# A change to a kernel

A Trainium2 kernel in raw Bass. Each change is traced through the code before it is run; then its result is given, and at the end why.

## The inputs

From the reference program:

~~~python
kernel_name = 'mk_flamingo_gated_d1_seqx_r4_394ff0'
~~~

The reference program's inputs, by name, type and shape:

~~~text
x: float32 [16, 128, 1024]
ctx_4096: float32 [16, 128, 1024]
g_xattn: float32 [1]
g_ffn: float32 [1]
L0_xattn_weight: float32 [128, 128, 3]
L0_ffn_W_res: float32 [16, 1024]
L0_ffn_W_pre: float32 [4, 1024]
L0_ffn_W_post: float32 [4, 1024]
L0_ffn_H_res_base: float32 [4, 4]
L0_ffn_H_pre_base: float32 [4]
L0_ffn_H_post_base: float32 [4]
L0_ffn_gate: float32 [1]
L0_ffn_W_branch: float32 [256, 256]
~~~

## The kernel

This version passes the check below. Parts that the changes do not touch are left out, as marked.

~~~python
from contextlib import ExitStack
import concourse.bass as bass
from concourse import mybir
F32 = mybir.dt.float32
BF16 = mybir.dt.bfloat16
ALU = mybir.AluOpType
ACT = mybir.ActivationFunctionType
AX = mybir.AxisListType
P = 128
TAPS = 3
DOTS = 2
PARTS = 3
LN_EPS = 1e-5
RMS_EPS = 1.1920929e-07
COS_EPS = 1e-8
SINKHORN_ITERS = 50
SINKHORN_TAU = 0.1
def at(b, k=1, plus=0):
    reg, off = b
    return reg * (2 * k) + (off * k + plus)
def exists(b, n):
    return not isinstance(b[0], int) or 0 <= b[1] < n
def reused(b, depth):
    return not isinstance(b[0], int) or b[1] >= depth
# ... lines 25 to 28 left out
def later(b, d):
    return (b[0], b[1] + d)
def group_of(tap, c):
    return (TAPS * c + tap) // P
def build(nc, x, ctx4, g_xattn, g_ffn, weight, w_res, w_pre, w_post, res_base, pre_base, post_base, gate,
          w_branch, out):
    NB, C, T = x.shape
    NS = pre_base.shape[0]
    DC = T // NS
    NL = NS * NS + 2 * NS
    LP = 32
    NCH = T // P
    H = T // 2
    HS = NS // 2
    MIXT = (NS + 1) * HS - 1
    MIXD = NS * HS + 1
# ... lines 45 to 51 stand in the diff
            return stack.enter_context(nc.sbuf_tensor(name, shape, dt))
        def ps(name, shape, dt=F32):
            return stack.enter_context(nc.psum_tensor(name, shape, dt))
        def sem(name):
            return stack.enter_context(nc.semaphore(name))
        ident = sb("ident", [P, P])
# ... lines 58 to 69 left out
        crow = sb("crow", [P, LP])
        wsum = sb("wsum", [P, LP])
        gt = sb("gt", [P, 8])
        xs = [sb(f"xs{s}", [P, T]) for s in range(2)]
        es = [sb(f"es{s}", [P, T]) for s in range(2)]
        sq = [sb(f"sq{s}", [P, T + 2]) for s in range(2)]
        pr = [sb(f"pr{s}", [P, T + 2]) for s in range(2)]
# ... lines 77 to 87 left out
        eps = sb("eps", [P, 1])
# ... lines 89 to 91 left out
        sdx = sb("sdx", [P, 1])
# ... lines 93 to 96 left out
        bn2 = sb("bn2", [P, NB, 2, 6])
        xt = sb("xt", [P, NCH, P])
        lgs = sb("lgs", [P, P])
        keep = sb("keep", [P, NB + 2, T])
        mv = sb("mv", [P, NB, 2])
        raw = sb("raw", [P, NB, LP])
        ve = sb("ve", [P, NB])
        rstd = sb("rstd", [P, NB])
        rms = sb("rms", [P, NB])
        rs = sb("rs", [P, NB])
        mx = sb("mx", [P, NB, 2])
        logit = sb("logit", [P, NB, NL])
        tmp = sb("tmp", [P, NB, NL])
        z = sb("z", [P, NB, NS, NS])
        zm = sb("zm", [P, NB, NS])
        kk = sb("kk", [P, NB, NS, NS])
        kt = sb("kt", [P, NB, NS, NS])
        ssum = sb("ssum", [P, NB, NS])
        av = sb("av", [P, NB, NS])
        bv = sb("bv", [P, NB, NS])
        ln_ = sb("ln_", [P, NB, NS])
        aij = sb("aij", [P, NB, NS * NS])
        hpp = sb("hpp", [P, NB, 2, NS])
        hsum = sb("hsum", [P, NB, 2])
        bias = sb("bias", [P, NB])
        pbias = sb("pbias", [P, NB])
        coefs = sb("coefs", [P, NB, 32])
        dg = [sb(f"dg{s}", [P, MIXT, P]) for s in range(2)]
        dpre = [sb(f"dpre{s}", [P, NS, P]) for s in range(2)]
        xp = sb("xp", [P, DC])
        xpt = sb("xpt", [P, 2, P])
        ya = sb("ya", [P, NB, DC])
        DM = ps("DM", [P, 2, 512])
        ATT = [ps(f"ATT{k}", [P, 512]) for k in range(TAPS)]
        CV = [ps(f"CV{h}", [P, 512]) for h in range(2)]
        XT = ps("XT", [P, 512])
        DT = DM[:, 0]
        RP = DM[0:NCH * 9, 1, 3 * P:3 * P + P // 2].bitcast(BF16)
# ... lines 135 to 143 stand in the diff
        xin = [sem(f"s_xin{s}") for s in range(2)]
        kept = [sem(f"s_kept{s}") for s in range(2)]
        prod = [sem(f"s_prod{e}") for e in range(2)]
        sink = [sem(f"s_sink{e}") for e in range(2)]
        outd = [sem(f"s_outd{s}") for s in range(2)]
# ... lines 149 to 162 stand in the diff
            return keep[:, bass.ds(at(b, 1, 2), 1), j * DC:(j + 1) * DC].rearrange("p a t -> p (a t)")
        def y_of(b):
            return ya[:, bass.ds(at(b), 1), :].rearrange("p a c -> p (a c)")
        def out_of(b, i, n=1):
            return keep[:, bass.ds(at(b), 1), i * DC:(i + n) * DC].rearrange("p a t -> p (a t)")
        @block.sync
        def _(sp):
            def load_e(b):
                n = ahead(sp, at(b))
                if reused(b, 2):
                    sp.wait_ge(S["sq"], at(b, 1, -1))
                    sp.wait_ge(S["pr"], at(b, 1, -1))
                sp.dma_start(es[b[1] % 2][:], ctx4[bass.ds(n, 1)].rearrange("a c t -> (a c) t")
                             ).then_inc(ein[b[1] % 2], 16)
# ... lines 177 to 184 left out
            def step(u):
                if exists(later(u, 3), NB):
                    load_e(later(u, 3))
                keep_x2(u)
                if exists(later(u, 2), NB):
                    load_x(later(u, 2))
# ... lines 191 to 228 left out
        def _(pool):
# ... lines 230 to 240 left out
            for s in range(2):
                pool.memset(sq[s][:, 0:1], 0.0).then_inc(S["padz"], 1)
                pool.memset(sq[s][:, T + 1:T + 2], 0.0).then_inc(S["padz"], 1)
                pool.memset(pr[s][:, 0:1], 0.0).then_inc(S["padz"], 1)
                pool.memset(pr[s][:, T:T + 2], 0.0).then_inc(S["padz"], 1)
            pool.memset(gs[0][:, 0:1], 0.0).then_inc(S["padz"], 1)
            pool.memset(gs[2][:, T - 1:T], 0.0).then_inc(S["padz"], 1)
# ... lines 248 to 253 left out
                               pattern=[[9, NCH], [3, 3]], channel_multiplier=-1).then_inc(S["pick"], 1)
            pool.memset(fold[:], 0.0).then_inc(S["fld"], 1)
            for g in range(4):
# ... lines 257 to 269 stand in the diff
                if reused(b, 1):
                    pool.wait_ge(S["RP"], at(b))
                pool.tensor_tensor(split[:, :, :, 0], sims[:], one3, ALU.mult).then_inc(S["hi"], 1)
                pool.wait_ge(S["hi"], at(b, 1, 1))
                pool.tensor_tensor(rest[:], sims[:], split[:, :, :, 0], ALU.subtract).then_inc(S["res"], 1)
                pool.wait_ge(S["res"], at(b, 1, 1))
                pool.tensor_tensor(split[:, :, :, 1], rest[:], one3, ALU.mult).then_inc(S["mid"], 1)
# ... lines 277 to 318 stand in the diff
            act.wait_ge(S["ident"], 3)
            act.activation(ident_b[:], ident[:], ACT.Copy).then_inc(S["con"], 1)
            act.wait_ge(S["crs"], 1)
            act.activation(gt[:, 0:2], crow[:, 24:26], ACT.Tanh).then_inc(S["tan"], 1)
            act.activation(gt[:, 4:5], crow[:, 26:27], ACT.Exp, scale=-1.0).then_inc(S["tan"], 1)
            def square(b):
                s = b[1] % 2
                act.wait_ge(ein[s], at((b[0], b[1] // 2 * 2), 8, 16))
                if reused(b, 2):
                    act.wait_ge(S["dots"], at(b, 1, -1))
                act.activation(sq[s][:, 1:T + 1], es[s][:], ACT.Square).then_inc(S["sq"], 1)
            def dots_out(b):
                act.wait_ge(S["dots"], at(b, 1, 1))
                if reused(b, 1):
                    act.wait_ge(S["dT"], at(b))
                act.activation(dsb[:], DT[:, 0:QW + 2], ACT.Copy).then_inc(S["dsb"], 1)
# ... lines 335 to 349 left out
            def sqrt_sims(b):
                act.wait_ge(S["nm"], at(b, 1, 1))
                act.activation(nq[:], nm[:], ACT.Sqrt).then_inc(S["nq"], 1)
            def xt_out(b, h):
                act.wait_ge(S["XT"], at(b, 2, 1 + h))
                if h == 0 and reused(b, 1):
                    act.wait_ge(S["LGP"], at(b))
                act.activation(xt[:, 4 * h:4 * h + 4, :], XT[:].rearrange("p (a c) -> p a c", a=4), ACT.Copy
                               ).then_inc(S["xt"], 1)
            def lgp_out(b):
                act.wait_ge(S["LGP"], at(b, 1, 1))
                act.activation(lgs[:], LGP, ACT.Copy).then_inc(S["lgs"], 1)
            def rr_out(b):
                act.wait_ge(S["RP"], at(b, 1, 1))
                if reused(b, 2):
                    act.wait_ge(S["att"], at(b, 6, -6))
                act.activation(rr[b[1] % 2][:], RP, ACT.Copy).then_inc(S["rr"], 1)
            def lg_out(b):
# ... lines 368 to 406 stand in the diff
                for j in range(NS):
                    act.activation(dpre[b[1] % 2][:, j, :], ident[:], ACT.Copy, scale=coef(b, 20 + j)
                                   ).then_inc(S["dpre"], 1)
            def pre_out(b):
# ... lines 411 to 417 stand in the diff
                act.activation(xpt[:], XT[:, 0:2 * P].rearrange("p (a c) -> p a c", a=2), ACT.Copy
                               ).then_inc(S["xpt"], 1)
            def y_out(b):
                act.wait_ge(S["y"], at(b, 1, 1))
                act.activation(y_of(b), DT[:, 0:DC], ACT.Copy).then_inc(S["ysb"], 1)
            def ystep(b):
                pre_out(b)
                branch_out(b)
                if exists(later(b, 2), NB):
                    pre_diagonals(later(b, 2))
                y_out(b)
            act.wait_ge(S["cpre"], 1)
            pre_diagonals((0, 0))
# ... lines 431 to 449 stand in the diff
                    act.wait_ge(S["mixt"], at(b, HS, -HS))
                for i in range(HS):
                    act.activation(out_of(b, i), x2_of(b, 0), ACT.Identity, bias=coef(b, 24 + i),
                                   scale=coef(b, (NS + 1) * i)).then_inc(S["som"], 1)
            def mix_out(b, n):
# ... lines 455 to 476 stand in the diff
            pe.wait_ge(S["cdma"], 6 * 16)
            pe.matmul(XT[:, 0:27], ones[0:1, :], row[0:1, 0:27], start=True, stop=True).then_inc(S["cro"], 1)
            pe.wait_ge(S["wnat"], 16)
            wv = w_nat[:].rearrange("o (c k) -> o k c", k=TAPS)
            for k in range(TAPS):
                pe.transpose(CV[0][:, k * P:(k + 1) * P], wv[:, k, :], ident[:]).then_inc(S["wgt"], 1)
            def logit_weights():
                pe.wait_ge(S["wl1"], 64)
                pe.wait_ge(S["crs"], 1)
                for j in range(NCH):
                    pe.transpose(XT[:, 64 + j * LP:64 + (j + 1) * LP], wl_nat[:, j * P:(j + 1) * P],
                                 ident[0:LP, 0:LP]).then_inc(S["wlt"], 1)
# ... lines 489 to 493 left out
            def dots(b):
# ... lines 495 to 537 left out
            def x2_turn(b, h):
# ... lines 539 to 544 left out
                elif reused(b, 1):
                    pe.wait_ge(S["raw"], at(b))
# ... lines 547 to 549 left out
                i.then_inc(S["XT"], 1)
            def logits(b):
                pe.wait_ge(S["xt"], at(b, 2, 2))
                for r in range(2):
                    for g in range(4):
                        j = 4 * r + g
                        i = pe.matmul(LGP[32 * g:32 * g + 32, :], wl[:, j, :], xt[:, j, :], start=(r == 0),
                                      stop=(r == 1), tile_position=(0, 32 * g))
                i.then_inc(S["LGP"], 1)
            def logits_turn(b):
                pe.wait_ge(S["lgs"], at(b, 1, 1))
# ... lines 561 to 567 stand in the diff
                        spread(t, 0, k)
                if exists(l, NB):
                    x2_turn(l, 0)
                if exists(n, NB):
                    dots(n)
                if exists(l, NB):
                    x2_turn(l, 1)
                if exists(t, NB):
                    spread(t, 1, 0)
                    conv(t, 0, 0)
                if exists(n, NB):
                    dots_turn(n)
                if exists(t, NB):
                    for k in range(1, TAPS):
                        spread(t, 1, k)
                        conv(t, 0, k)
                if exists(l, NB):
                    logits(l)
                if first(t):
                    logit_weights()
                if exists(t, NB):
                    conv(t, 1, 0)
                    conv(t, 1, 1)
                if exists(n, NB):
                    sims_turn(n)
                if exists(t, NB):
                    conv(t, 1, 2)
                if first(t):
                    logit_weight_sums()
                if exists(l, NB):
                    logits_turn(l)
# ... lines 599 to 603 left out
            steps(pe, step)
            def pre(b):
                s = b[1] % 2
                pe.wait_ge(S["dpre"], at(b, NS, NS))
# ... lines 608 to 614 stand in the diff
                pe.wait_ge(S["pre"], at(b, 1, 1))
                if reused(b, 1):
                    pe.wait_ge(S["xpt"], at(b))
                for r in range(2):
                    i = pe.transpose(XT[:, r * P:(r + 1) * P], xp[:, r * P:(r + 1) * P], ident[:])
                i.then_inc(S["xpT"], 1)
            def branch(b):
                pe.wait_ge(S["xpt"], at(b, 1, 1))
                if reused(b, 1):
                    pe.wait_ge(S["ysb"], at(b))
                for r in range(2):
                    i = pe.matmul(DT[:, 0:DC], xpt[:, r, :], wb[:, r, :], start=(r == 0), stop=(r == 1))
                i.then_inc(S["y"], 1)
            def ystep(b):
                pre_turn(b)
                if exists(later(b, 1), NB):
                    pre(later(b, 1))
                branch(b)
            for s in range(2):
                pe.wait_ge(kept[s], 16 * NB // 2)
# ... lines 635 to 649 stand in the diff
                for j in range(last + 1):
# ... lines 651 to 667 stand in the diff
            for k in range(TAPS):
                edges = [min(c for c in range(C) if group_of(k, c) == g) for g in range(3)] + [C]
                for g in range(3):
                    n = edges[g + 1] - edges[g]
                    dve.tensor_copy(sel[:, :, k, edges[g]:edges[g + 1]],
                                    pick[:, :, g:g + 1].broadcast_to([NCH * 9, NCH, n])
                                    ).then_inc(S["sel"], 1)
            dve.wait_ge(S["cro"], 1)
            dve.tensor_copy(crow[:, 0:27], XT[:, 0:27]).then_inc(S["crs"], 1)
            dve.wait_ge(S["tan"], 2)
            dve.wait_ge(S["wgt"], 3)
            dve.tensor_scalar(wg[:].rearrange("p k o -> p (k o)"), CV[0][:, 0:TAPS * P], gt[:, 0:1], None,
                              ALU.mult).then_inc(S["wgv"], 1)
            dve.tensor_scalar(gt[:, 5:6], gt[:, 4:5], 1.0, None, ALU.add).then_inc(S["tanv"], 1)
# ... lines 682 to 694 left out
            def scale_x(b, h, k):
                s = b[1] % 2
                lo, hi = h * H, (h + 1) * H
# ... lines 698 to 738 left out
            def residual(b, h):
                s = b[1] % 2
                dve.wait_ge(S["conv"], at(b, 6, 3 * h + 3))
                if h == 0 and reused(b, 2):
                    dve.wait_ge(kept[s], at((b[0], b[1] // 2 * 2), 8))
                    dve.wait_ge(S["XT"], at(b, 2, -2))
                dve.tensor_tensor(x2[s][:, h * H:(h + 1) * H], CV[h][:], xs[s][:, h * H:(h + 1) * H], ALU.add
                                  ).then_inc(S["x2"], 1)
            def stats_x2(b, h):
                s = b[1] % 2
# ... lines 749 to 767 stand in the diff
                    cosines(n)
                if exists(t, NB):
                    scale_x(t, 1, 2)
                if first(t):
# ... lines 772 to 877 stand in the diff
                elif j == 1:
                    dve.wait_ge(S["som"], at(b, HS, i + 1))
                else:
                    dve.wait_ge(S["mixd"], at(b, MIXD, HS * (j - 2) + i + 1))
                o = out_of(b, i)
# ... lines 883 to 903 stand in the diff
_OUTS = [((16, 128, 1024), 'float32')]
def kernel(**inputs):
# ... lines 906 to 915 left out
    for i, (shape, dtype) in enumerate(_OUTS):
# ... lines 917 to 922 left out
~~~

## The check

Each version is built for the chip and then run in the instruction-level simulator with its race detector on. The run must end, and the outputs must be finite and agree with the reference within bounds. A version can fail by a data race, a semaphore race, a deadlock, NaN or inf, wrong values, a read of memory that it has not written, or a refusal by the build. The simulator fills memory that was never written with NaN and refuses most reads of bytes that still belong to an earlier tile.

## Change 1, to the kernel above

~~~diff
--- before.py
+++ after.py
@@ -45,7 +45,11 @@
     HB = NB // 2
     halves = (slice(0, HB), slice(HB, NB))
     HALFWAY = SINKHORN_ITERS // 2
+    PA = HALFWAY // (HB - 2)
+    PM = HALFWAY // HB
+    FIRST = HB + 2
     QW = T // 4
+    assert PA * (HB - 2) == HALFWAY - 1 == PM * HB
     assert NS == 4 and C == P and H == 512 and NB % 2 == 0 and DC == 2 * P
     with ExitStack() as stack:
         def sb(name, shape, dt=F32):
@@ -135,9 +139,10 @@
         LGP = XT[:, 0:P]
         LG = XT[:, 0:LP]
         MB = [CV, ATT[0:2]]
+        PB = [ATT[2], DM[:, 1]]
         names = """wlz cdma ident unit pick sel wnat wl1 wlt wlc wgt cro crs tan tanv wgv fld padz con
             sq pr dots dsb dT nm nq inv ww sims hi res mid split RP rr att g sumx mvx ssq sdx rsx ws conv x2
-            bn2 mv XT xt LGP lgs LG raw v1 a1 v2 ch
+            bn2 mv XT xt LGP lgs LG raw ch ve rstd rms rs z kk hpp lnab cmix
             cpre dpre xpm pre xpT xpt y ysb seen mixd som dg mixt mixo"""
         S = {n: sem("s_" + n) for n in names.split()}
         ein = [sem(f"s_ein{s}") for s in range(2)]
@@ -149,14 +154,45 @@
         block = stack.enter_context(nc.Block())
         def last(t):
             return isinstance(t[0], int) and t[1] == NB
-        def steps(eng, step):
+        def nothing(t, k):
+            pass
+        def steps(eng, step, setup=nothing, iteration=nothing):
             for t in range(-2, 2):
                 step((0, t))
-            with eng.Fori(1, NB // 2 - 1) as i:
+            with eng.Fori(1, HB // 2) as i:
                 step((i, 0))
                 step((i, 1))
-            for t in range(NB - 2, NB + 1):
-                step((0, t))
+            step((0, HB))
+            step((0, HB + 1), setup)
+            with eng.Fori(FIRST // 2, NB // 2 - 1) as i:
+                step((i, 0), iteration)
+                step((i, 1), iteration)
+            step((0, NB - 2), iteration)
+            step((0, NB - 1), iteration)
+            step((0, NB))
+        def msteps(eng, mstep):
+            for t in range(0, 2):
+                mstep((0, t), True)
+            with eng.Fori(1, HB // 2 - 1) as i:
+                mstep((i, 0), True)
+                mstep((i, 1), True)
+            for t in range(HB - 2, HB):
+                mstep((0, t), True)
+            with eng.Fori(HB // 2, NB // 2 - 1) as i:
+                mstep((i, 0), False)
+                mstep((i, 1), False)
+            for t in range(NB - 2, NB):
+                mstep((0, t), False)
+        def half_a(t, k):
+            final = isinstance(t[0], int) and t[1] == NB - 1
+            if k >= 2 * (PA + final):
+                return None
+            return at(t, PA, k // 2 - PA * FIRST), k % 2
+        def half_m(t, k):
+            start = isinstance(t[0], int) and t[1] == 0
+            if k >= 2 * (PM + start):
+                return None
+            return at(t, PM, HALFWAY + 1 - start + k // 2), k % 2
         def coef(b, c, n=1):
             return coefs[:, bass.ds(at(b), 1), c:c + n].rearrange("p a l -> p (a l)")
         def x2_of(b, j):
@@ -257,13 +293,16 @@
                 pool.wait_ge(S["fld"], g + 1)
                 pool.affine_select(out=fold[:], in_=fold[:], compare_op=ALU.not_equal, fill=1.0, base=-32 * g,
                                    pattern=[[-1, LP]], channel_multiplier=1).then_inc(S["fld"], 1)
-            def products(b):
-                s = b[1] % 2
-                pool.wait_ge(ein[s], at((b[0], b[1] // 2 * 2), 8, 16))
-                if reused(b, 2):
-                    pool.wait_ge(S["dots"], at(b, 1, -1))
-                pool.tensor_tensor(pr[s][:, 1:T], es[s][:, 1:T], es[s][:, 0:T - 1], ALU.mult
-                                   ).then_inc(S["pr"], 1)
+            def products(b, q):
+                s = b[1] % 2
+                if q == 0:
+                    pool.wait_ge(ein[s], at((b[0], b[1] // 2 * 2), 8, 16))
+                    if reused(b, 2):
+                        pool.wait_ge(S["dots"], at(b, 1, -1))
+                lo, hi = max(q * QW, 1), (q + 1) * QW
+                i = pool.tensor_tensor(pr[s][:, lo:hi], es[s][:, lo:hi], es[s][:, lo - 1:hi - 1], ALU.mult)
+                if q == 3:
+                    i.then_inc(S["pr"], 1)
             one3 = ones[:, 0:3 * NCH].rearrange("p (q m) -> p q m", m=3)
             def split3(b):
                 pool.wait_ge(S["sims"], at(b, 2, 2))
@@ -277,42 +316,68 @@
                 pool.wait_ge(S["mid"], at(b, 1, 1))
                 pool.tensor_tensor(split[:, :, :, 2], rest[:], split[:, :, :, 1], ALU.subtract
                                    ).then_inc(S["split"], 1)
-            def step(t):
-                if exists(later(t, 2), NB):
-                    products(later(t, 2))
+            def multiply(i, n, e):
+                hs = halves[e]
+                v = (bv, av)[n][:, hs]
+                pool.wait_ge(sink[e], i * 4 + (2 * n + 1))
+                pool.tensor_tensor(kt[:, hs], kk[:, hs], v.unsqueeze(2 + n).broadcast_to([P, HB, NS, NS]),
+                                   ALU.mult).then_inc(prod[e], 1)
+            def multiply_a(t, k):
+                h = half_a(t, k)
+                if h:
+                    multiply(*h, 0)
+            def step(t, beside=nothing):
+                for q in range(4):
+                    beside(t, q)
+                    if exists(later(t, 2), NB):
+                        products(later(t, 2), q)
+                beside(t, 4)
+                beside(t, 5)
                 if exists(later(t, 1), NB):
                     split3(later(t, 1))
-            steps(pool, step)
-            pool.wait_ge(S["a1"], 5)
-            def multiply(i):
-                for n in range(2):
-                    for e, hs in enumerate(halves):
-                        v = (bv, av)[n][:, hs]
-                        v = v.unsqueeze(2 + n).broadcast_to([P, HB, NS, NS])
-                        if n or not isinstance(i, int) or i:
-                            pool.wait_ge(sink[e], i * 4 + 2 * n)
-                        pool.tensor_tensor(kt[:, hs], kk[:, hs], v, ALU.mult).then_inc(prod[e], 1)
-            def run(start, end, unroll):
-                with pool.Fori(start, end, unroll) as i:
-                    for u in range(unroll):
-                        multiply(i + u)
-            multiply(0)
-            run(1, HALFWAY, 4)
-            pool.wait_ge(S["a1"], 8)
-            multiply(HALFWAY)
-            run(HALFWAY + 1, SINKHORN_ITERS, 4)
-            pool.wait_ge(S["v1"], 6)
-            def diagonals(b):
-                if reused(b, 2):
+                for k in range(6, 10):
+                    beside(t, k)
+            steps(pool, step, nothing, multiply_a)
+            pool.wait_ge(S["kk"], 3)
+            with pool.Fori(0, HALFWAY, 5) as i:
+                for u in range(5):
+                    for n in range(2):
+                        multiply(i + (HALFWAY + u), n, 0)
+                        multiply(i + u, n, 1)
+            pool.wait_ge(S["cmix"], 1)
+            def diagonals(b, c):
+                if c == 0 and reused(b, 2):
                     pool.wait_ge(S["mixt"], at(b, HS, -HS))
-                pool.tensor_tensor(dg[b[1] % 2][:], ident[:].unsqueeze(1).broadcast_to([P, MIXT, P]),
-                                   coef(b, HS * (NS + 1), MIXT).unsqueeze(2).broadcast_to([P, MIXT, P]), ALU.mult
-                                   ).then_inc(S["dg"], 1)
-            diagonals((0, 0))
-            diagonals((0, 1))
-            with pool.Fori(1, NB // 2) as i:
-                diagonals((i, 0))
-                diagonals((i, 1))
+                pool.tensor_tensor(dg[b[1] % 2][:, 3 * c:3 * c + 3], ident[:].unsqueeze(1).broadcast_to([P, 3, P]),
+                                   coef(b, HS * (NS + 1) + 3 * c, 3).unsqueeze(2).broadcast_to([P, 3, P]),
+                                   ALU.mult).then_inc(S["dg"], 1)
+            def mstep(t):
+                n = later(t, 1)
+                for k in range(3):
+                    multiply(*half_m(t, k), 1)
+                for c in range(3):
+                    multiply(*half_m(t, 3 + c), 1)
+                    if exists(n, HB):
+                        diagonals(n, c)
+                for k in (6, 7):
+                    if half_m(t, k):
+                        multiply(*half_m(t, k), 1)
+            for c in range(3):
+                diagonals((0, 0), c)
+            pool.wait_ge(S["kk"], 4)
+            for t in range(0, 2):
+                mstep((0, t))
+            with pool.Fori(1, HB // 2 - 1) as i:
+                mstep((i, 0))
+                mstep((i, 1))
+            for t in range(HB - 2, HB):
+                mstep((0, t))
+            pool.wait_ge(S["cmix"], 2)
+            with pool.Fori(HB // 2, NB // 2) as i:
+                for c in range(3):
+                    diagonals((i, 0), c)
+                for c in range(3):
+                    diagonals((i, 1), c)
         @block.scalar
         def _(act):
             act.wait_ge(S["unit"], 2 + DOTS)
@@ -368,39 +433,61 @@
                 act.wait_ge(S["LG"], at(b, 1, 1))
                 act.activation(raw[:, bass.ds(at(b), 1), :].rearrange("p a l -> p (a l)"), LG, ACT.Copy
                                ).then_inc(S["raw"], 1)
-            def step(t):
+            def setup(t, k):
+                sinkhorn_start(0, k)
+            def sinkhorn_start(e, k):
+                hs = halves[e]
+                if k == 0:
+                    act.wait_ge(S["ve"], e + 1)
+                    act.activation(rstd[:, hs], ve[:, hs], ACT.Sqrt).then_inc(S["rstd"], 1)
+                if k == 1:
+                    act.wait_ge(S["rms"], e + 1)
+                    act.activation(rs[:, hs], rms[:, hs], ACT.Sqrt).then_inc(S["rs"], 1)
+                if k == 2:
+                    act.wait_ge(S["z"], e + 1)
+                    act.activation(kk[:, hs], z[:, hs], ACT.Exp).then_inc(S["kk"], 1)
+                    act.activation(bv[:, hs], zm[:, hs], ACT.Exp).then_inc(sink[e], 1)
+                if k == 2 and e == 0:
+                    act.activation(gt[:, 7:8], eps[:], ACT.Sqrt)
+            def step(t, beside=nothing):
                 f, n, l = later(t, 2), later(t, 1), later(t, -1)
                 if exists(l, NB):
                     xt_out(l, 0)
                 if exists(f, NB):
                     square(f)
                 if first(n):
-                    act.activation(sdx[:], eps[:], ACT.Sqrt)
+                    act.activation(gt[:, 7:8], eps[:], ACT.Sqrt)
+                beside(t, 0)
                 if exists(n, NB):
                     dots_out(n)
                 if exists(l, NB):
                     xt_out(l, 1)
+                beside(t, 1)
                 if exists(n, NB):
                     sqrt_sims(n)
                     mean_x(n)
                     deviation_x(n)
                 if last(t):
-                    act.wait_ge(S["v1"], 1)
-                    act.activation(rstd[:], ve[:], ACT.Sqrt).then_inc(S["a1"], 1)
+                    sinkhorn_start(1, 0)
                 if exists(l, NB):
                     lgp_out(l)
                 if exists(n, NB):
                     rr_out(n)
                 if last(t):
-                    act.wait_ge(S["v1"], 2)
-                    act.activation(rs[:], rms[:], ACT.Sqrt).then_inc(S["a1"], 1)
+                    sinkhorn_start(1, 1)
                 if exists(l, NB):
                     lg_out(l)
-            steps(act, step)
-            act.wait_ge(S["v1"], 3)
-            act.activation(hpp[:], hpp[:], ACT.Exp).then_inc(S["a1"], 1)
-            act.activation(kk[:], z[:], ACT.Exp).then_inc(S["a1"], 1)
-            act.activation(bv[:], zm[:], ACT.Exp).then_inc(S["a1"], 1)
+                beside(t, 2)
+            steps(act, step, setup)
+            def logarithms(e, its):
+                act.wait_ge(sink[e], 1 + 4 * its)
+                act.activation(ln_[:, halves[e]], bv[:, halves[e]], ACT.Ln).then_inc(S["lnab"], 1)
+                act.activation(av[:, halves[e]], av[:, halves[e]], ACT.Ln).then_inc(S["lnab"], 1)
+            logarithms(0, HALFWAY)
+            act.wait_ge(S["z"], 2)
+            act.activation(kk[:, halves[0]], z[:, halves[0]], ACT.Exp).then_inc(S["kk"], 1)
+            sinkhorn_start(1, 2)
+            act.activation(hpp[:], hpp[:], ACT.Exp).then_inc(S["hpp"], 1)
             def pre_diagonals(b):
                 if reused(b, 2):
                     act.wait_ge(S["xpm"], at(b, 1, -1))
@@ -411,7 +498,7 @@
                 act.wait_ge(S["xpm"], at(b, 1, 1))
                 if reused(b, 1):
                     act.wait_ge(S["xpT"], at(b))
-                act.activation(xp[:], CV[b[1] % 2][:, 0:DC], ACT.Identity, bias=coef(b, 28)
+                act.activation(xp[:], PB[b[1] % 2][:, 0:DC], ACT.Identity, bias=coef(b, 28)
                                ).then_inc(S["pre"], 1)
             def branch_out(b):
                 act.wait_ge(S["xpT"], at(b, 1, 1))
@@ -431,19 +518,9 @@
             pre_diagonals((0, 1))
             ystep((0, 0))
             ystep((0, 1))
-            with act.Fori(1, NB // 4) as i:
+            with act.Fori(1, HB // 2) as i:
                 ystep((i, 0))
                 ystep((i, 1))
-            act.wait_ge(S["v1"], 4)
-            act.activation(av[:], av[:], ACT.Ln).then_inc(S["a1"], 1)
-            act.activation(ln_[:], bv[:], ACT.Ln).then_inc(S["a1"], 1)
-            act.wait_ge(S["v1"], 5)
-            act.activation(kk[:], z[:], ACT.Exp).then_inc(S["a1"], 1)
-            with act.Fori(NB // 4, NB // 2 - 1) as i:
-                ystep((i, 0))
-                ystep((i, 1))
-            ystep((0, NB - 2))
-            ystep((0, NB - 1))
             def start_streams(b):
                 if reused(b, 2):
                     act.wait_ge(S["mixd"], at(b, MIXD, -MIXD))
@@ -455,22 +532,29 @@
                 act.wait_ge(S["mixt"], at(b, HS, HS - n))
                 act.activation(out_of(b, HS + n), MB[n][b[1] % 2][:, 0:DC], ACT.Identity,
                                bias=coef(b, 24 + HS + n)).then_inc(S["mixo"], 1)
-            def mstep(t):
+            def mstep(t, early):
+                if early:
+                    pre_out(later(t, HB))
                 mix_out(t, 1)
+                if early and t[1] == HB - 1:
+                    act.wait_ge(S["cmix"], 2)
                 if exists(later(t, 1), NB):
                     start_streams(later(t, 1))
+                if early:
+                    branch_out(later(t, HB))
                 mix_out(t, 0)
+                if early:
+                    if exists(later(t, HB + 2), NB):
+                        pre_diagonals(later(t, HB + 2))
+                    y_out(later(t, HB))
+            logarithms(1, HALFWAY)
             act.wait_ge(kept[0], 16 * NB // 2)
             act.wait_ge(kept[1], 16 * NB // 2)
-            act.wait_ge(S["v1"], 6)
+            act.wait_ge(S["cmix"], 1)
             start_streams((0, 0))
-            for t in range(0, 2):
-                mstep((0, t))
-            with act.Fori(1, NB // 2 - 1) as i:
-                mstep((i, 0))
-                mstep((i, 1))
-            for t in range(NB - 2, NB):
-                mstep((0, t))
+            act.wait_ge(S["z"], 3)
+            act.activation(kk[:, halves[1]], z[:, halves[1]], ACT.Exp).then_inc(S["kk"], 1)
+            msteps(act, mstep)
         @block.tensor
         def _(pe):
             pe.wait_ge(S["ident"], 3)
@@ -561,7 +645,7 @@
                 if reused(b, 1):
                     pe.wait_ge(S["raw"], at(b))
                 pe.matmul(LG, lgs[:], fold[:], start=True, stop=True).then_inc(S["LG"], 1)
-            def step(t):
+            def step(t, beside=nothing):
                 n, l = later(t, 1), later(t, -1)
                 if exists(t, NB):
                     for k in range(TAPS):
@@ -608,7 +692,7 @@
                 if reused(b, 2):
                     pe.wait_ge(S["pre"], at(b, 1, -1))
                 for j in range(NS):
-                    i = pe.matmul(CV[s][:, 0:DC], dpre[s][:, j, :], x2_of(b, j), start=(j == 0),
+                    i = pe.matmul(PB[s][:, 0:DC], dpre[s][:, j, :], x2_of(b, j), start=(j == 0),
                                   stop=(j == NS - 1))
                 i.then_inc(S["xpm"], 1)
             def pre_turn(b):
@@ -635,15 +719,13 @@
             pre((0, 0))
             ystep((0, 0))
             ystep((0, 1))
-            with pe.Fori(1, NB // 2 - 1) as i:
+            with pe.Fori(1, HB // 2) as i:
                 ystep((i, 0))
                 ystep((i, 1))
-            ystep((0, NB - 2))
-            ystep((0, NB - 1))
             def mix(b, n):
                 s = b[1] % 2
                 if n == 1:
-                    pe.wait_ge(S["dg"], at(b, 1, 1))
+                    pe.wait_ge(S["dg"], at(b, 3, 3))
                 if reused(b, 2):
                     pe.wait_ge(S["mixo"], at(b, HS, -HS - n))
                 last = NS - n
@@ -651,17 +733,17 @@
                     i = pe.matmul(MB[n][s][:, 0:DC], dg[s][:, n * (NS + 1) + j, :],
                                   x2_of(b, j) if j < NS else y_of(b), start=(j == 0), stop=(j == last))
                 i.then_inc(S["mixt"], 1)
-            def mstep(t):
+            def mstep(t, early):
                 mix(t, 1)
+                if early:
+                    pre_turn(later(t, HB))
                 mix(t, 0)
-            pe.wait_ge(S["ysb"], NB)
-            for t in range(0, 2):
-                mstep((0, t))
-            with pe.Fori(1, NB // 2 - 1) as i:
-                mstep((i, 0))
-                mstep((i, 1))
-            for t in range(NB - 2, NB):
-                mstep((0, t))
+                if early:
+                    if exists(later(t, HB + 1), NB):
+                        pre(later(t, HB + 1))
+                    branch(later(t, HB))
+            pe.wait_ge(S["ysb"], HB)
+            msteps(pe, mstep)
         @block.vector
         def _(dve):
             dve.wait_ge(S["pick"], 3)
@@ -749,19 +831,22 @@
                 dve.wait_ge(S["x2"], at(b, 2, 1 + h))
                 dve.bn_stats(bn2[:, bass.ds(at(b), 1), h, :].rearrange("p a l -> p (a l)"),
                              x2[s][:, h * H:(h + 1) * H]).then_inc(S["bn2"], 1)
-            def step(t):
+            def step(t, beside=nothing):
                 n, l = later(t, 1), later(t, -1)
-                if exists(t, NB):
-                    for k in range(TAPS):
+                for k in range(TAPS):
+                    if exists(t, NB):
                         scale_x(t, 0, k)
+                    beside(t, k)
                 if exists(l, NB):
                     stats_x2(l, 1)
                 if exists(t, NB):
                     scale_x(t, 1, 0)
+                beside(t, 3)
                 if exists(n, NB):
                     norms(n)
                 if exists(t, NB):
                     scale_x(t, 1, 1)
+                beside(t, 4)
                 if exists(n, NB):
                     norms2(n)
                     norms3(n)
@@ -772,106 +857,141 @@
                     logit_weights()
                 if exists(t, NB):
                     residual(t, 0)
+                beside(t, 5)
                 if exists(n, NB):
                     scale_w(n)
                 if exists(t, NB):
                     stats_x2(t, 0)
+                beside(t, 6)
+                if exists(t, NB):
                     residual(t, 1)
+                for k in range(7, 10):
+                    beside(t, k)
                 if first(t):
                     logit_weight_sums()
-            steps(dve, step)
             ch = [0]
             def link(ins):
                 ch[0] += 1
                 ins.then_inc(S["ch"], 1)
                 dve.wait_ge(S["ch"], ch[0])
-            def wide(a, n):
-                return a.unsqueeze(2).broadcast_to([P, NB, n])
-            dve.wait_ge(S["bn2"], 2 * NB)
-            for b in range(NB):
-                dve.bn_aggr(mv[:, b, :], bn2[:, b]).then_inc(S["mv"], 1)
-            dve.wait_ge(S["mv"], NB)
+            def wide(a, hs, n):
+                return a[:, hs].unsqueeze(2).broadcast_to([P, hs.stop - hs.start, n])
+            def over_j(a, hs):
+                return a[:, hs].unsqueeze(3).broadcast_to([P, hs.stop - hs.start, NS, NS])
+            def over_i(a, hs):
+                return a[:, hs].unsqueeze(2).broadcast_to([P, hs.stop - hs.start, NS, NS])
             mean, var = mv[:, :, 0], mv[:, :, 1]
-            dve.tensor_scalar(ve[:], var, LN_EPS, None, ALU.add).then_inc(S["v1"], 1)
-            dve.wait_ge(S["a1"], 1)
-            link(dve.reciprocal(rstd[:], rstd[:]))
-            link(dve.tensor_tensor(rms[:], rstd[:], rstd[:], ALU.mult))
-            link(dve.tensor_tensor(rms[:], rms[:], var, ALU.mult))
-            link(dve.tensor_scalar(rms[:], rms[:], RMS_EPS, None, ALU.add))
-            dve.sem_inc(S["v1"], 1)
-            link(dve.tensor_tensor(tmp[:], wsum[:, 0:NL].unsqueeze(1).broadcast_to([P, NB, NL]),
-                                   wide(mean, NL), ALU.mult))
-            dve.wait_ge(S["raw"], NB)
-            link(dve.tensor_tensor(tmp[:], raw[:, :, 0:NL], tmp[:], ALU.subtract))
-            dve.wait_ge(S["a1"], 2)
-            link(dve.reciprocal(rs[:], rs[:]))
-            link(dve.tensor_tensor(rs[:], rs[:], rstd[:], ALU.mult))
-            link(dve.tensor_tensor(tmp[:], tmp[:], wide(rs[:], NL), ALU.mult))
-            link(dve.tensor_tensor(logit[:], tmp[:], crow[:, 0:NL].unsqueeze(1).broadcast_to([P, NB, NL]),
-                                   ALU.add))
-            pp = logit[:, :, 16:24].rearrange("p b (w n) -> p b w n", w=2)
-            link(dve.tensor_reduce(mx[:], pp, AX.X, ALU.max))
-            link(dve.tensor_tensor(hpp[:], pp, mx[:].unsqueeze(3).broadcast_to([P, NB, 2, NS]), ALU.subtract))
-            link(dve.tensor_scalar(z[:].rearrange("p b i j -> p b (i j)"), logit[:, :, 0:16], 1.0 / SINKHORN_TAU,
-                                   None, ALU.mult))
-            link(dve.tensor_reduce(zm[:], z[:], AX.X, ALU.max))
-            link(dve.tensor_tensor(z[:], z[:], zm[:].unsqueeze(3).broadcast_to([P, NB, NS, NS]), ALU.subtract))
-            link(dve.tensor_reduce(zm[:], z[:].rearrange("p b i j -> p b j i"), AX.X, ALU.max))
-            link(dve.tensor_tensor(z[:], z[:], zm[:].unsqueeze(2).broadcast_to([P, NB, NS, NS]), ALU.subtract))
-            dve.sem_inc(S["v1"], 1)
-            dve.wait_ge(S["a1"], 5)
-            link(dve.tensor_reduce(hsum[:], hpp[:], AX.X, ALU.add))
-            link(dve.reciprocal(hsum[:], hsum[:]))
-            link(dve.tensor_tensor(hpp[:], hpp[:], hsum[:].unsqueeze(3).broadcast_to([P, NB, 2, NS]), ALU.mult))
             c5 = coefs[:, :, 0:20].rearrange("p b (i j) -> p b i j", i=NS)
-            link(dve.tensor_tensor(coefs[:, :, 20:24], hpp[:, :, 0, :], wide(rstd[:], NS), ALU.mult))
-            link(dve.tensor_reduce(pbias[:], coefs[:, :, 20:24], AX.X, ALU.add))
-            link(dve.tensor_tensor(pbias[:], pbias[:], mean, ALU.mult))
-            link(dve.tensor_scalar(coefs[:, :, 28], pbias[:], -1.0, None, ALU.mult))
-            dve.sem_inc(S["cpre"], 1)
+            def variances(e):
+                hs = halves[e]
+                dve.wait_ge(S["bn2"], 2 * hs.stop)
+                for b in range(hs.start, hs.stop):
+                    dve.bn_aggr(mv[:, b, :], bn2[:, b]).then_inc(S["mv"], 1)
+                dve.wait_ge(S["mv"], hs.stop)
+                dve.tensor_scalar(ve[:, hs], var[:, hs], LN_EPS, None, ALU.add).then_inc(S["ve"], 1)
+            def squares(e):
+                hs = halves[e]
+                dve.wait_ge(S["rstd"], e + 1)
+                link(dve.reciprocal(rstd[:, hs], rstd[:, hs]))
+                link(dve.tensor_tensor(rms[:, hs], rstd[:, hs], rstd[:, hs], ALU.mult))
+                link(dve.tensor_tensor(rms[:, hs], rms[:, hs], var[:, hs], ALU.mult))
+                dve.tensor_scalar(rms[:, hs], rms[:, hs], RMS_EPS, None, ALU.add).then_inc(S["rms"], 1)
+            def logits(e):
+                hs = halves[e]
+                shape = [P, HB, NL]
+                link(dve.tensor_tensor(tmp[:, hs], wsum[:, 0:NL].unsqueeze(1).broadcast_to(shape),
+                                       wide(mean, hs, NL), ALU.mult))
+                dve.wait_ge(S["raw"], hs.stop)
+                link(dve.tensor_tensor(tmp[:, hs], raw[:, hs, 0:NL], tmp[:, hs], ALU.subtract))
+                dve.wait_ge(S["rs"], e + 1)
+                link(dve.reciprocal(rs[:, hs], rs[:, hs]))
+                link(dve.tensor_tensor(rs[:, hs], rs[:, hs], rstd[:, hs], ALU.mult))
+                link(dve.tensor_tensor(tmp[:, hs], tmp[:, hs], wide(rs, hs, NL), ALU.mult))
+                link(dve.tensor_tensor(logit[:, hs], tmp[:, hs], crow[:, 0:NL].unsqueeze(1).broadcast_to(shape),
+                                       ALU.add))
+            def exponents(e):
+                hs = halves[e]
+                zh, zmh = z[:, hs], zm[:, hs]
+                link(dve.tensor_scalar(zh.rearrange("p b i j -> p b (i j)"), logit[:, hs, 0:16],
+                                       1.0 / SINKHORN_TAU, None, ALU.mult))
+                link(dve.tensor_reduce(zmh, zh, AX.X, ALU.max))
+                link(dve.tensor_tensor(zh, zh, over_j(zm, hs), ALU.subtract))
+                link(dve.tensor_reduce(zmh, zh.rearrange("p b i j -> p b j i"), AX.X, ALU.max))
+                dve.tensor_tensor(zh, zh, over_i(zm, hs), ALU.subtract).then_inc(S["z"], 1)
+            def setup(t, k):
+                if k == 0:
+                    variances(0)
+                if k == 3:
+                    squares(0)
+                if k == 5:
+                    logits(0)
+                if k == 6:
+                    exponents(0)
             def total(i, n, e):
                 dve.wait_ge(prod[e], i * 2 + (n + 1))
                 w = kt[:, halves[e]]
                 dve.tensor_reduce(ssum[:, halves[e]], w.rearrange("p b i j -> p b j i") if n else w, AX.X,
                                   ALU.add).then_inc(sink[e], 1)
             def invert(i, n, e):
-                dve.wait_ge(sink[e], i * 4 + (2 * n + 1))
+                dve.wait_ge(sink[e], i * 4 + (2 * n + 2))
                 dve.reciprocal((av, bv)[n][:, halves[e]], ssum[:, halves[e]]).then_inc(sink[e], 1)
-            def iterate(i):
-                for n in range(2):
-                    for e in range(2):
-                        total(i, n, e)
-                        invert(i, n, e)
-            def run(start, end):
-                iterate(start)
-                with dve.Fori(start + 1, end, 4) as i:
-                    for u in range(4):
-                        iterate(i + u)
-                for e in range(2):
-                    dve.wait_ge(sink[e], 4 * end)
-            run(0, HALFWAY)
-            dve.sem_inc(S["v1"], 1)
+            def iterate_a(t, k):
+                h = half_a(t, k)
+                if h:
+                    total(*h, 0)
+                    invert(*h, 0)
+            def absorb(e):
+                hs = halves[e]
+                dve.wait_ge(S["lnab"], 2 * e + 2)
+                link(dve.tensor_tensor(z[:, hs], z[:, hs], over_j(av, hs), ALU.add))
+                dve.memset(bv[:, hs], 1.0).then_inc(S["ch"], 1)
+                ch[0] += 1
+                dve.tensor_tensor(z[:, hs], z[:, hs], over_i(ln_, hs), ALU.add).then_inc(S["z"], 1)
+            def mix_coefficients(e):
+                hs = halves[e]
+                ah = aij[:, hs]
+                a4 = ah.rearrange("p b (i j) -> p b i j", i=NS)
+                dve.wait_ge(sink[e], 1 + 4 * SINKHORN_ITERS)
+                link(dve.tensor_tensor(kt[:, hs], kk[:, hs], over_j(av, hs), ALU.mult))
+                link(dve.tensor_tensor(a4, kt[:, hs], over_i(bv, hs), ALU.mult))
+                link(dve.tensor_scalar(ah, ah, gt[:, 2:3], None, ALU.mult))
+                link(dve.tensor_scalar(aij[:, hs, 0:16:5], aij[:, hs, 0:16:5], gt[:, 3:4], None, ALU.add))
+                link(dve.tensor_tensor(ah, ah, wide(rs, hs, 16), ALU.mult))
+                link(dve.tensor_reduce(zm[:, hs], a4, AX.X, ALU.add))
+                link(dve.tensor_tensor(zm[:, hs], zm[:, hs], wide(mean, hs, NS), ALU.mult))
+                link(dve.tensor_scalar(coefs[:, hs, 24:28], zm[:, hs], -1.0, None, ALU.mult))
+                link(dve.tensor_copy(c5[:, hs, :, 0:NS], a4))
+                dve.tensor_scalar(coefs[:, hs, 0:20:6], aij[:, hs, 0:16:5], 1.0, None, ALU.add
+                                  ).then_inc(S["cmix"], 1)
+            steps(dve, step, setup, iterate_a)
+            every = slice(0, NB)
+            variances(1)
+            squares(1)
+            logits(1)
+            pp = logit[:, :, 16:24].rearrange("p b (w n) -> p b w n", w=2)
+            link(dve.tensor_reduce(mx[:], pp, AX.X, ALU.max))
+            link(dve.tensor_tensor(hpp[:], pp, mx[:].unsqueeze(3).broadcast_to([P, NB, 2, NS]), ALU.subtract))
+            absorb(0)
+            exponents(1)
+            dve.wait_ge(S["hpp"], 1)
+            link(dve.tensor_reduce(hsum[:], hpp[:], AX.X, ALU.add))
+            link(dve.reciprocal(hsum[:], hsum[:]))
+            link(dve.tensor_tensor(hpp[:], hpp[:], hsum[:].unsqueeze(3).broadcast_to([P, NB, 2, NS]), ALU.mult))
+            link(dve.tensor_tensor(coefs[:, :, 20:24], hpp[:, :, 0, :], wide(rstd, every, NS), ALU.mult))
+            link(dve.tensor_reduce(pbias[:], coefs[:, :, 20:24], AX.X, ALU.add))
+            link(dve.tensor_tensor(pbias[:], pbias[:], mean, ALU.mult))
             link(dve.tensor_scalar(c5[:, :, :, NS], hpp[:, :, 1, :], gt[:, 1:2], None, ALU.mult))
             link(dve.tensor_scalar(rs[:], rstd[:], gt[:, 1:2], None, ALU.mult))
-            dve.wait_ge(S["a1"], 7)
-            link(dve.tensor_tensor(z[:], z[:], av[:].unsqueeze(3).broadcast_to([P, NB, NS, NS]), ALU.add))
-            link(dve.tensor_tensor(z[:], z[:], ln_[:].unsqueeze(2).broadcast_to([P, NB, NS, NS]), ALU.add))
-            link(dve.memset(bv[:], 1.0))
-            dve.sem_inc(S["v1"], 1)
-            dve.wait_ge(S["a1"], 8)
-            run(HALFWAY, SINKHORN_ITERS)
-            A4 = aij[:].rearrange("p b (i j) -> p b i j", i=NS)
-            link(dve.tensor_tensor(kt[:], kk[:], av[:].unsqueeze(3).broadcast_to([P, NB, NS, NS]), ALU.mult))
-            link(dve.tensor_tensor(A4, kt[:], bv[:].unsqueeze(2).broadcast_to([P, NB, NS, NS]), ALU.mult))
-            link(dve.tensor_scalar(aij[:], aij[:], gt[:, 2:3], None, ALU.mult))
-            link(dve.tensor_scalar(aij[:, :, 0:16:5], aij[:, :, 0:16:5], gt[:, 3:4], None, ALU.add))
-            link(dve.tensor_tensor(aij[:], aij[:], wide(rs[:], 16), ALU.mult))
-            link(dve.tensor_reduce(zm[:], A4, AX.X, ALU.add))
-            link(dve.tensor_tensor(zm[:], zm[:], wide(mean, NS), ALU.mult))
-            link(dve.tensor_scalar(coefs[:, :, 24:28], zm[:], -1.0, None, ALU.mult))
-            link(dve.tensor_copy(c5[:, :, :, 0:NS], A4))
-            link(dve.tensor_scalar(coefs[:, :, 0:20:6], aij[:, :, 0:16:5], 1.0, None, ALU.add))
-            dve.sem_inc(S["v1"], 1)
+            dve.tensor_scalar(coefs[:, :, 28], pbias[:], -1.0, None, ALU.mult).then_inc(S["cpre"], 1)
+            with dve.Fori(0, HALFWAY, 5) as i:
+                for u in range(5):
+                    for n in range(2):
+                        total(i + (HALFWAY + u), n, 0)
+                        invert(i + (HALFWAY + u), n, 0)
+                        total(i + u, n, 1)
+                        invert(i + u, n, 1)
+            mix_coefficients(0)
+            absorb(1)
             def mix(b, i, j):
                 if i > HS:
                     dve.wait_ge(S["mixo"], at(b, HS, 1))
@@ -883,21 +1003,34 @@
                 src = x2_of(b, j) if j < NS else y_of(b)
                 dve.scalar_tensor_tensor(out=o, in0=src, scalar=coef(b, (NS + 1) * i + j), in1=o,
                                          op0=ALU.mult, op1=ALU.add).then_inc(S["mixd"], 1)
-            def mstep(t):
-                for j in range(1, NS + 1):
-                    for i in range(HS):
-                        mix(t, i, j)
+            def mstep(t, early):
+                def beside(k):
+                    if early and half_m(t, k):
+                        total(*half_m(t, k), 1)
+                        invert(*half_m(t, k), 1)
+                mix(t, 0, 1)
+                mix(t, 1, 1)
+                beside(0)
+                mix(t, 0, 2)
+                beside(1)
+                mix(t, 1, 2)
+                mix(t, 0, 3)
+                beside(2)
+                mix(t, 1, 3)
+                beside(3)
+                mix(t, 0, NS)
+                mix(t, 1, NS)
+                beside(4)
                 mix(t, HS + 1, NS)
+                for k in range(5, 8):
+                    beside(k)
+                if early and t[1] == HB - 1:
+                    mix_coefficients(1)
+                    dve.wait_ge(S["ysb"], NB)
             for s in range(2):
                 dve.wait_ge(kept[s], 16 * NB // 2)
-            dve.wait_ge(S["ysb"], NB)
-            for t in range(0, 2):
-                mstep((0, t))
-            with dve.Fori(1, NB // 2 - 1) as i:
-                mstep((i, 0))
-                mstep((i, 1))
-            for t in range(NB - 2, NB):
-                mstep((0, t))
+            dve.wait_ge(S["ysb"], HB)
+            msteps(dve, mstep)
     return nc
 _INS = ['x', 'ctx_4096', 'g_xattn', 'g_ffn', 'L0_xattn_weight', 'L0_ffn_W_res', 'L0_ffn_W_pre', 'L0_ffn_W_post',
         'L0_ffn_H_res_base', 'L0_ffn_H_pre_base', 'L0_ffn_H_post_base', 'L0_ffn_gate', 'L0_ffn_W_branch']
~~~

### Trace

1. Inventory by hunk.
   - Constants PA, PM, FIRST and an assert.
   - PB, which takes the PSUM banks ATT[2] and DM[:, 1]. The names v1/a1/v2 become ve, rstd, rms, rs, z, kk, hpp, lnab and cmix.
   - `steps` is split, with `setup`/`iteration` callbacks. `msteps`, `half_a` and `half_m` are new.
   - Pool: `products` in quarters; multiplies spread into the steps; `diagonals` in thirds (dg, 3 increments a block).
   - Act: `sinkhorn_start`, `logarithms`, kk/bv per half, PB read in `pre_out`, branch work moved into `mstep`.
   - PE: PB as the target of `pre`, dg wait at 3 per block, branch work in `mstep`.
   - DVE: the chain is cut into functions per half (mv, ve, rms, tmp, z, zm, av, bv, ln_, coefs), new `mstep`.

2. Constants. NB = 16 gives HB = 8 and HALFWAY = 25. PA = 25 // 6 = 4, PM = 25 // 8 = 3, FIRST = 10. The assert asks 24 == 24 == 24 and holds.

3. Does `steps` still cover each t once? It runs -2..1, then Fori(1, 4) gives 2..7, then 8, then 9 with setup, then Fori(5, 7) gives 10..13, then 14, 15 and 16. This is the old range. `later(t, 2)` reaches 15 inside the loop at t = 13, in range. The caller in the sync block is left out.

4. Iteration counts. `half_a` at t = 10: `at(t, 4, k//2 - 40)` = 0..3. At t = 15 the extra pair gives 20..24. So half 0 has 0..24 in the steps. `half_m` at t = 0 has 8 values of k: 25..28. t = 1 gives 29..31, t = 7 gives 47..49. The loop `Fori(0, HALFWAY, 5)` does half 0's 25..49 and half 1's 0..24. Each half has 50 iterations.

5. The sink/prod chain. Act's bv Exp raises sink[e] to 1. `multiply` waits 4i + 2n + 1, `total` raises to 4i + 2n + 2, `invert` waits that and raises to 4i + 2n + 3. For i = 0: 1, 2, 3, then n = 1: 3, 4, 5. i = 1 waits 5, which matches. `logarithms` waits 1 + 4·25 = 101, the value after iteration 24. prod gains 2 per iteration, and `total` waits 2i + n + 1. This chain is consistent.

6. `diagonals`: MIXT = 5·2 - 1 = 9, three pieces of 3. PE waits `at(b, 3, 3)`, which is 3(b + 1). It matches. In `mstep` Pool makes block t + 1 up to 7, then waits cmix ≥ 2 and makes 8..15. DVE raises cmix a second time at t = 7, after its mixes of block 7, whose dg came from Pool's mstep 6. No cycle appears there. Act at t = 7 does `mix_out(t, 1)` before waiting for cmix, and that is what DVE's `mix(t, HS + 1, NS)` waits for.

7. PB banks. `MB = [CV, ATT[0:2]]` uses CV and ATT[0..1], and PB uses ATT[2] and DM bank 1, while DT is DM bank 0 and XT is another. Once mixing and `pre` overlap, their banks are disjoint. RP, in DM bank 1, belongs to the steps, which precede the first `pre` in PE's queue. `act.wait_ge(S["xpm"], ...)` orders Act's read of PB.

8. Now the semaphore S["z"], which carries the z tile from DVE to Act. The increments, in DVE's program order:
   - `setup` at step 9, k = 6: `exponents(0)` ends with `.then_inc(S["z"], 1)`, so z = 1.
   - After the steps: `absorb(0)` ends with `.then_inc(S["z"], 1)`, so z = 2.
   - Next line, `exponents(1)`: z = 3.
   - After the 25-iteration loop, `absorb(1)`: z = 4.

   The waits on Act are `sinkhorn_start(0, 2)` with `act.wait_ge(S["z"], e + 1)`, that is 1; then `act.wait_ge(S["z"], 2)` ahead of kk of half 0; then `sinkhorn_start(1, 2)` with e + 1 = 2; then `act.wait_ge(S["z"], 3)` ahead of the second kk of half 1. No wait asks for 4.

9. Does the wait of 2 in `sinkhorn_start(1, 2)` cover `exponents(1)`? Value 2 is met at the end of `absorb(0)`. DVE then starts `exponents(1)`, five instructions that write z[:, 8:16] and zm[:, 8:16], four of them held by `link`. Act, after one Exp of half 0, passes its wait at once and issues `act.activation(kk[:, hs], z[:, hs], ACT.Exp)` and `act.activation(bv[:, hs], zm[:, hs], ACT.Exp)` with hs = slice(8, 16). So Act reads z and zm of half 1 while DVE is writing them.

10. Is there any other edge that orders them? Act's earlier waits are rstd/rms for half 1, which come from `variances(1)`/`squares(1)`, before `logits(1)`. `logarithms(0, 25)` waits on sink[0] only. S["ch"] is waited for by DVE alone. The hpp wait runs the other way and lies later on Act. The Trainium skill's overview says that engines are parallel and that unsynchronised access to the same memory is a hazard unless a semaphore stands between. None does here.

11. The second kk of half 1. Act comes there after `logarithms(1, HALFWAY)` and after `act.wait_ge(S["cmix"], 1)`. z is already 3 from `exponents(1)`, so nothing waits for `absorb(1)`, which DVE issues right after `mix_coefficients(0)`. `absorb(1)` changes z[:, 8:16] in place twice, while Act's Exp reads it. This is a second unordered pair. If Act reads early, kk lacks the absorbed scaling while bv is reset to 1, and the values are off too.

12. Could a hang come first? All waits on z are at most 3 and four increments come. `absorb(0)` needs lnab ≥ 2, given by `logarithms(0)`, which needs sink[0] ≥ 101, reached at t = 15. kk reaches 3 and later 4, so Pool passes. No hang is met before the pair of step 9.

13. Could NaN be met first? z and zm of half 1 are first written in `exponents(1)`, so an early read of z could find unwritten bytes. Whether it does depends on the timing of Act's Exp of half 0, perhaps with a table load before it, against DVE's first instruction. The missing order holds on every schedule.

14. Remaining places. `products` increments only on its fourth quarter. Each Q7 core works through its own partitions in turn, so its four parts come in order. gt[:, 7:8] lies in a tile 8 wide and serves only as scratch in the printed lines.

15. Weighing. The certain fault is the count on S["z"]: `exponents(1)` is the third increment, but its reader waits for 2, and `absorb(1)` is the fourth, but its reader waits for 3. The first pair met is Act's Exp of z/zm of half 1 against DVE's writes. A data race is to be expected; NaN or wrong values would be a possible consequence on some timings.

Verdict before the run: it fails with a data race (chance of passing: 4 in 100).

### Result

The version failed with a data race.

~~~text
RaceCondition: Single-core race (core 0)
READ(z) without proper synchronization with prior op WRITE(z) which is DVE instruction #437, but this READ is only synchronized with DVE instructions through #436.
Prior Instruction I-4715 : DVE TensorScalarPtr out=[dt.float32@z_set+128:[[256, 128], [1, 128]]] in=[dt.float32@logit_set+192:[[384, 128], [24, 8], [1, 16]], 10] op0=AluOpType.mult reverse0=False op1=AluOpType.bypass reverse1=False apply_transpose=False is_tensor_scalar_addr=False is_scalar_tensor_tensor=False is_tensor_tensor_scan=False negate_second_output=False  update:S[s_ch]++1
Current Instruction I-1386 : ACT Activation wait:S[s_z]>=2 out=[dt.float32@kk_set+128:[[256, 128], [1, 128]]] in=[dt.float32@z_set+128:[[256, 128], [1, 128]], 0, 1, 0] func=ActivationFunctionType.Exp  update:S[s_kk]++1
  F
~~~

## Trying a fix

Steps 8, 9 and 11 found it. The prior write z_set+128 is `exponents(1)`'s first instruction, DVE #437; the Act Exp with `wait:S[s_z]>=2` is `sinkhorn_start(1, 2)`, covered only through #436, the end of `absorb(0)`. That reader needs 3, and `absorb(1)`'s reader needs 4.

~~~diff
--- before.py
+++ after.py
@@ -445,5 +445,5 @@
                     act.activation(rs[:, hs], rms[:, hs], ACT.Sqrt).then_inc(S["rs"], 1)
                 if k == 2:
-                    act.wait_ge(S["z"], e + 1)
+                    act.wait_ge(S["z"], 2 * e + 1)
                     act.activation(kk[:, hs], z[:, hs], ACT.Exp).then_inc(S["kk"], 1)
                     act.activation(bv[:, hs], zm[:, hs], ACT.Exp).then_inc(sink[e], 1)
@@ -553,5 +553,5 @@
             act.wait_ge(S["cmix"], 1)
             start_streams((0, 0))
-            act.wait_ge(S["z"], 3)
+            act.wait_ge(S["z"], 4)
             act.activation(kk[:, halves[1]], z[:, halves[1]], ACT.Exp).then_inc(S["kk"], 1)
             msteps(act, mstep)
~~~

The four waits become 1, 2, 3 and 4, one for each DVE increment in its order. The waits close no cycle: `exponents(1)` precedes DVE's hpp wait, and `absorb(1)` needs lnab 4, which `logarithms(1, HALFWAY)` gives before Act waits for 4. The kk wait of 4 then also covers the memset of bv. What remains is a hidden fault in the overlapped mixing, whose printed counts for dg, mixt, mixo and ysb agree. Chance of passing: 86 in 100.

The patched version passed the check.

The run confirms that the waits of 1, 2, 3 and 4 build, end without a race and give values within bounds; it was not run on a chip. The patch cures the fault. The order that it adds is only what the Exps of half 1 need, and no part of the change is given up. The second hunk was not tested alone, so its need rests on the count. The printed lines show no other wait on `S["z"]` to mend.

## Why change 1 failed

The rule is in the Trainium skill's overview: engines run in parallel, and unsynchronised access to the same memory is a hazard. A wait for a count orders its reader only after the increments up to that count.

Before the change one chain served the whole batch. Act waited for `S["v1"]` at 3 and at 5 before its two Exps of `z`, and DVE raised those values with `dve.sem_inc` after its linked writes. No second half stood between.

A chip would be exposed too, since no other printed wait orders the pair; the wrong result on a chip is not run.

The trace in hindsight. The trace's forecast was right, by the real cause. Steps 8 and 9 decided it. Step 10 ruled out another edge, though it misnames one wait: for half 1 Act waits on `S["ve"]` and `S["rms"]`, while `S["rstd"]` is what Act raises.

Step 14 agrees with the GPSIMD page. Completion does not hold back the next Pool instruction, but each core serves its own 16 partitions of every instruction and starts the next as soon as it finishes its share of the last. All four quarters cover the same partitions, so each core takes its parts in order. The patched version keeps these quarters, and its simulator pass does not settle the chip.

The second fault, of step 11, was real by count and is mended in the patched version, though no run showed it by itself. Step 13's NaN did not show: the failing run stopped at the race.

Step 3 left the caller in the sync block open, since it is not printed.

To carry over. When a whole-batch chain is split into halves that share one semaphore, list every increment in the producer's program order and compare each wait's number with that list, because an index such as `e + 1` is wrong once another increment, here that of `absorb(0)`, falls between the halves.
